# A change to a kernel

A Trainium2 kernel in raw Bass. Each change is traced through the code before it is run; then its result is given, and at the end why.

## The inputs

From the reference program:

~~~python
kernel_name = 'mk_gnn_resnorm_d4_gnn_r32_79ebe5'
~~~

The reference program's inputs, by name, type and shape:

~~~text
x: float32 [256, 768]
src: int32 [4352]
dst: int32 [4352]
L0_gnn_W1: float32 [768, 6144]
L0_gnn_a_src1: float32 [8, 768]
L0_gnn_a_dst1: float32 [8, 768]
L0_gnn_b1: float32 [6144]
L0_gnn_W2: float32 [6144, 768]
L0_gnn_a_src2: float32 [1, 768]
L0_gnn_a_dst2: float32 [1, 768]
L0_gnn_b2: float32 [768]
L1_gnn_W: float32 [768, 768]
L1_gnn_b: float32 [768]
L2_gnn_W1: float32 [768, 2048]
L2_gnn_att_src1: float32 [4, 512]
L2_gnn_att_dst1: float32 [4, 512]
L2_gnn_b1: float32 [2048]
L2_gnn_W2: float32 [2048, 768]
L2_gnn_att_src2: float32 [1, 768]
L2_gnn_att_dst2: float32 [1, 768]
L2_gnn_b2: float32 [768]
L3_gnn_W: float32 [64, 64]
L3_gnn_attn_l: float32 [1, 12, 64]
L3_gnn_attn_r: float32 [1, 12, 64]
L3_gnn_W_res: float32 [64, 64]
~~~

## The kernel

This version passes the check below. Parts that the changes do not touch are left out, as marked.

~~~python
from contextlib import ExitStack
import concourse.bass as bass
from concourse import mybir
F32 = mybir.dt.float32
F32R = mybir.dt.float32r
BF16 = mybir.dt.bfloat16
I32 = mybir.dt.int32
ALU = mybir.AluOpType
ACT = mybir.ActivationFunctionType
P = 128
BANK = 512
NEG_SLOPE = 0.2
ATT_EPS = 1e-16
LN_EPS = 1e-5
MASKED = -1e30
class GatLayer:
    def __init__(self, heads, width, att, head, pair, w1, w2, w2_used, w1_k, w2_k):
        self.heads, self.width = heads, width
        self.att, self.head, self.pair = att, head, pair
        self.w1, self.w2, self.w2_used = w1, w2, w2_used
        self.w1_k, self.w2_k = w1_k, w2_k
        self.blocks = width // P
        self.pairs = self.blocks // 2
def gnn_kernel(nc, x, src, dst,
               l0_w1, l0_as1, l0_ad1, l0_b1, l0_w2, l0_as2, l0_ad2, l0_b2,
               l1_w, l1_b,
               l2_w1, l2_as1, l2_ad1, l2_b1, l2_w2, l2_as2, l2_ad2, l2_b2,
               l3_w, l3_al, l3_ar, l3_wres, out):
    N, D = x.shape
    T = N // P
    KD = D // P
    XP = KD // 2
    EC = src.shape[0] // P
    H0, C0 = l0_as1.shape
    H2, C2 = l2_as1.shape
    H3, C3 = l3_al.shape[1], l3_al.shape[2]
    assert T == 2 and KD % 2 == 0 and C0 == D and H3 * C3 == D and 2 * C3 == P and EC % 2 == 0
    KU = KD // 2
    UNIT = KU * D
    RING = T * D // N
    LEAD = EC % RING + RING
    LATE = 3 * RING
    L0 = GatLayer(H0, C0, att=0, head=0, pair=0, w1=0, w2=0, w2_used=0, w1_k=KU, w2_k=KU)
    L2 = GatLayer(H2, C2, att=H0 + 1, head=H0, pair=H0 * L0.pairs, w1=H0, w2=H0 + 1,
                  w2_used=2 * H0, w1_k=KU, w2_k=C2 // P // 2)
    HEAD_PIECES = {D: [(0, BANK), (BANK, D - BANK)], C2: [(0, C2)]}
    HEAD_AT = {D: 0, C2: BANK}
    ACC_PIECES = [[(0, BANK), (BANK, D - BANK)], [(0, D - BANK), (D - BANK, BANK)]]
    with ExitStack() as ctx:
        def sb(name, shape, dt=F32):
            return ctx.enter_context(nc.sbuf_tensor(name, shape, dt))
        def sem(name):
            return ctx.enter_context(nc.semaphore(name))
# ... lines 54 to 61 left out
        h_hi = sb("h_hi", [P, T, D], F32R)
        h_lo = sb("h_lo", [P, T, D], F32R)
        z = sb("z", [P, KD, N])
        z_pos = sb("z_pos", [P, 2, N])
        z_hi = sb("z_hi", [P, KD, N], F32R)
# ... lines 67 to 84 left out
        at_hi = sb("at_hi", [P, T, N], F32R)
        at_lo = sb("at_lo", [P, T, N], F32R)
        at_f32 = z_pos[:, :, :]
        NB = L0.heads * L0.blocks + L2.heads * L2.blocks
        bias_col = sb("bias_col", [P, 3, NB])
        bias_now = sb("bias_now", [P, 3, L0.blocks])
# ... lines 91 to 111 left out
        HG = H3 // 2
        KC = P + 4
        whole = w_raw[:, :, :].rearrange("p a n -> p (a n)")
        taken = [0]
        def cut(size):
            taken[0] += size
            return whole[:, taken[0] - size:taken[0]]
# ... lines 119 to 135 left out
        denom3 = sb("denom3", [P, T, H3])
        rdenom3 = sb("rdenom3", [P, T, H3])
        heads_ps = ctx.enter_context(nc.psum_tensor("heads_ps", [P, 4 * BANK], F32))
        acc_ps = ctx.enter_context(nc.psum_tensor("acc_ps", [P, 3 * BANK], F32))
        misc_ps = ctx.enter_context(nc.psum_tensor("misc_ps", [P, BANK], F32))
        AGG_BANK = [0, 2, 3]
        WARM_HEAD, WARM_SCORES, WARM_SOFTMAX, WARM_NORM, WARM_SHIFTS, WARM_EXPS = 8, 12, 14, 14, 17, 12
        WARM_START, WARM_HEAD3 = 18, 2
        x_landed = sem("x_landed")
        edges_landed = sem("edges_landed")
        padded_landed = sem("padded_landed")
        bias_landed = sem("bias_landed")
        vec_landed = sem("vec_landed")
# ... lines 149 to 190 left out
        agg_done = sem("agg_done")
        elu_exp = sem("elu_exp")
        elu_pos = sem("elu_pos")
        z_ready = sem("z_ready")
        z_hi_ready = sem("z_hi_ready")
        z_lo_ready = sem("z_lo_ready")
# ... lines 197 to 233 left out
        first_ready3 = sem("first_ready3")
        summed3 = sem("summed3")
        stored = sem("stored")
        block = ctx.enter_context(nc.Block())
        def pair_ps(ps, p):
            return ps[:, p * BANK:(p + 1) * BANK].rearrange("p (c n) -> p c n", c=2)
        def src_bank(p):
            return pair_ps(misc_ps, 0) if p == 0 else pair_ps(acc_ps, p % 3)
        def wide_ps(t, g):
            o = (2 * t + g) * BANK
            return heads_ps[:, o:o + KD // 2 * KC].rearrange("p (k n) -> p k n", k=KD // 2)
        def features_ps(t, g):
            return wide_ps(t, g)[:, :, 0:P].rearrange("p k (c n) -> p k c n", c=2)
        def sums_ps(t, g):
            o = (2 * t + g) * BANK
            return heads_ps[:, o:o + HG * (C3 + 1)].rearrange("p (h n) -> p h n", h=HG)
        def spread(row, rows=P):
            return row.rearrange("(a n) -> a n", a=1).broadcast_to([rows, row.shape[0]])
        @block.sync
        def _(sp):
            def load_first(L, w1, i):
                w = w1.rearrange("(k p) n -> p k n", p=P)
                for j in range(2):
                    if not (L is L0 and isinstance(i, int) and i == 0):
                        sp.wait_ge(split_lo[j], i + L.w1)
                    sp.dma_start(
                        w_raw[:, j, 0:L.w1_k * L.width].rearrange("p (k n) -> p k n", k=L.w1_k),
                        w[:, j * L.w1_k:(j + 1) * L.w1_k, bass.ds(i * L.width, L.width)],
                    ).then_inc(raw_landed[j], 16)
            def load_second(L, w2, i):
                w = w2.rearrange("(k p) n -> p k n", p=P)
                for j in range(2):
                    if not (L is L0 and isinstance(i, int) and i == 0):
                        sp.wait_ge(split_lo[2 + j], i + L.w2)
                    sp.dma_start(
                        w_raw[:, 2 + j, 0:L.w2_k * D].rearrange("p (k n) -> p k n", k=L.w2_k),
                        w[:, bass.ds(i * L.blocks + j * L.w2_k, L.w2_k), :],
                    ).then_inc(raw_landed[2 + j], 16)
            def load_vectors(L, a_src, a_dst, i):
                width = a_src.shape[1]
                if not (L is L0 and isinstance(i, int) and i == 0):
                    sp.wait_ge(scores_ready, i * 2 * T + 2 * T * L.att)
                for e, a in enumerate((a_src, a_dst)):
                    row = a[bass.ds(i, 1), :] if a.shape[0] > 1 else a[0:1, :]
                    sp.dma_start(att_vec[:, e, 0:width], row.broadcast_to([P, width]))\
                        .then_inc(vec_landed, 16)
            def load_vectors2(L, a_src, a_dst):
                sp.wait_ge(scores_ready, 2 * T * (L.att + L.heads))
                for e, a in enumerate((a_src, a_dst)):
                    sp.dma_start(att_vec[:, e, :], a[0:1, :].broadcast_to([P, D])).then_inc(vec_landed, 16)
            def load_bias(l, b):
                if l:
                    sp.wait_ge(y_ready, 2 * T * l)
                for t in range(T):
                    sp.dma_start(xb[:, t, :], spread(b)).then_inc(bias_landed, 16)
# ... lines 289 to 314 left out
            for j in range(2):
                sp.wait_ge(split_lo[2 + j], H0)
                sp.dma_start(w_raw[:, 2 + j, :].rearrange("p (k n) -> p k n", k=KU),
                             w[:, j * KU:(j + 1) * KU, :]).then_inc(raw_landed[2 + j], 16)
# ... lines 319 to 335 left out
        def _(act):
            act.dma_start(edge_i[:, 1, :], src.rearrange("(p c) -> p c", p=P)).then_inc(edges_landed, 16)
            def split_slot(j, use, size):
                act.wait_ge(raw_landed[j], 16 * use + 16)
                act.activation(w_hi[:, j, 0:size], w_raw[:, j, 0:size], ACT.Copy).then_inc(split_hi[j], 1)
            def first_slots(L, i):
                for j in range(2):
                    if not (L is L0 and isinstance(i, int) and i == 0):
                        act.wait_ge(h_done, T * (L.head + i))
                    split_slot(j, i + L.w1, L.w1_k * L.width)
            def second_slot(L, i, j):
                if L is L2 and isinstance(i, int) and i == 0:
                    act.wait_ge(out_done, 2 * T * 2)
                elif not (isinstance(i, int) and i == 0):
                    act.wait_ge(w2_used, i * 2 + (L.w2_used - 2 + j + 1))
                split_slot(2 + j, i + L.w2, L.w2_k * D)
            def xt_high(e):
                for p in range(XP):
                    act.wait_ge(xt_turned, XP * e + p + 1)
                    act.activation(xt_hi[:, 2 * p:2 * p + 2, :], pair_ps(acc_ps, p), ACT.Copy)\
                        .then_inc(xt_hi_ready, 1)
            def exps(a):
                act.wait_ge(logit_ready, 2 * a + 2)
                for d in range(T):
                    act.activation(expd[:, d, :], logit[:, d, :], ACT.Exp, bias=neg_max[:, d:d + 1])\
                        .then_inc(exp_ready, 1)
            def copy_h(L, i, t):
                first = L is L0 and isinstance(i, int) and i == 0
                act.wait_ge(h_done, (i + L.head) * T + t + 1)
                if t == 0 and not first:
                    act.wait_ge(h_lo_ready, i + L.head)
                if t == 0 and first:
                    act.wait_ge(onehot_used, EC)
                at = HEAD_AT[L.width] + 2 * t * BANK
                act.activation(h_raw[:, t, 0:L.width], heads_ps[:, at:at + L.width], ACT.Copy)\
                    .then_inc(h_copied, 1)
            def head(L, i, next_first):
                a = i + L.att
                first = L is L0 and isinstance(i, int) and i == 0
                last = isinstance(i, int) and i == L.heads - 1
                for t in range(T):
                    if t or L is L0 or (isinstance(i, int) and i == 0):
                        copy_h(L, i, t)
                    act.wait_ge(h_copied, a * T + t + 1)
                    act.activation(h_hi[:, t, 0:L.width], h_raw[:, t, 0:L.width], ACT.Copy)\
                        .then_inc(h_hi_ready, 1)
                if next_first is not None:
                    first_slots(*next_first)
                exps(a)
                second_slot(L, i, 0)
                act.wait_ge(attn_turned, a + 1)
                act.activation(at_hi[:, :, :].rearrange("p s n -> p (s n)"), misc_ps[:, :], ACT.Copy)\
                    .then_inc(at_hi_ready, 1)
                if last or L is L2:
                    second_slot(L, i, 1)
                if L is L2 and not last:
                    copy_h(L, i + 1, 0)
                act.wait_ge(bias_now_ready, i + (L.head + 1))
                def elu_half(p):
                    g = i * L.pairs + (L.pair + p)
                    act.wait_ge(agg_done, g + 1)
                    if not first:
                        act.wait_ge(z_lo_ready, i * L.pairs + (L.pair + p + 1 - L.pairs))
                    for c in range(2):
                        k = 2 * p + c
                        act.activation(z[:, k, :], pair_ps(heads_ps, AGG_BANK[p])[:, c, :], ACT.Exp,
                                       bias=bias_now[:, 0, k:k + 1]).then_inc(elu_exp, 1)
                def z_high(p):
                    act.wait_ge(z_ready, i * L.pairs + (L.pair + p + 1))
                    act.activation(z_hi[:, 2 * p:2 * p + 2, :], z[:, 2 * p:2 * p + 2, :], ACT.Copy)\
                        .then_inc(z_hi_ready, 1)
                for p in range(L.pairs):
                    elu_half(p)
                    if p:
                        z_high(p - 1)
                z_high(L.pairs - 1)
                if L is L0 and not last:
                    second_slot(L, i, 1)
            def copy_conv():
                act.wait_ge(conv_turned, 1)
                act.wait_ge(dinv_ready, 1)
                for s in range(T):
                    act.activation(conv_t[:, s, :], pair_ps(misc_ps, 0)[:, s, :], ACT.Copy,
                                   scale=dinv[:, s:s + 1]).then_inc(conv_ready, 1)
            def second_attention(L):
                a = L.att + L.heads
                act.wait_ge(w2_used, L.w2_used + 2 * L.heads)
                if L is L0:
                    copy_conv()
                    split_slot(2, H0, UNIT)
                act.wait_ge(h_lo_ready, L.head + L.heads)
                act.wait_ge(scores_ready, 2 * T * (a + 1))
                for t in range(T):
                    act.activation(h_raw[:, t, :], acc_ps[:, t * D:(t + 1) * D], ACT.Copy)\
                        .then_inc(h_copied, 1)
                exps(a)
                act.wait_ge(attn_turned, a + 1)
                act.activation(at_f32.rearrange("p s n -> p (s n)"), misc_ps[:, :], ACT.Copy)\
                    .then_inc(at_f32_ready, 1)
                if L is L0:
                    split_slot(3, H0, UNIT)
# ... lines 437 to 453 left out
            for p in range(XP):
                act.wait_ge(xt_turned, XP * 3 + p + 1)
                act.activation(xt3[:, 2 * p:2 * p + 2, :], pair_ps(acc_ps, p), ACT.Copy).then_inc(xt3_ready, 1)
            act.wait_ge(score3_ready, 1)
            for t in range(T):
# ... lines 459 to 465 left out
            act.wait_ge(dst_turned, 1)
            act.activation(dst_rows, misc_ps[0:2 * H3, :], ACT.Copy).then_inc(dst_rows_ready, 1)
            for h in range(H3):
                act.wait_ge(dst_spread, h + 1)
# ... lines 470 to 481 left out
        def _(pool):
# ... lines 483 to 493 left out
            def low_slot(j, use, size):
                pool.wait_ge(split_hi[j], use + 1)
                pool.tensor_tensor(w_lo[:, j, 0:size], w_raw[:, j, 0:size], w_hi[:, j, 0:size].bitcast(F32),
                                   ALU.subtract).then_inc(split_lo[j], 1)
            def head(L, i, next_first):
                last = isinstance(i, int) and i == L.heads - 1
                if not last:
                    Ln, n = next_first
                    if L is L2:
                        low_slot(0, n + Ln.w1, Ln.w1_k * Ln.width)
                    low_slot(1, n + Ln.w1, Ln.w1_k * Ln.width)
                if last or L is L2:
                    low_slot(3, i + L.w2, L.w2_k * D)
                for p in range(L.pairs):
                    pool.wait_ge(z_hi_ready, i * L.pairs + (L.pair + p + 1))
                    ks = slice(2 * p, 2 * p + 2)
                    pool.tensor_tensor(z_lo[:, ks, :], z[:, ks, :], z_hi[:, ks, :].bitcast(F32),
                                       ALU.subtract).then_inc(z_lo_ready, 1)
                if L is L0 and not last:
                    low_slot(3, i + L.w2, L.w2_k * D)
                elif last and next_first is not None:
                    Ln, n = next_first
                    low_slot(1, n + Ln.w1, Ln.w1_k * Ln.width)
            def rstd_of(l):
                for t in range(T):
                    pool.wait_ge(var_ready, T * l + t + 1)
                    pool.tensor_scalar(var_eps[:, t:t + 1], mean_var[:, t, 1:2], LN_EPS, None, ALU.add)\
                        .then_inc(eps_added, 1)
                    pool.wait_ge(eps_added, T * l + t + 1)
                    pool.tensor_tensor(rstd[:, t:t + 1], var_eps[:, t:t + 1], minus_half[:, t:t + 1], ALU.pow)\
                        .then_inc(rstd_ready, 1)
            def add_bias(l):
                pool.wait_ge(bias_landed, 16 * T * (l + 1))
                for t in range(T):
                    if l:
                        pool.wait_ge(x_ready, T * (l - 1) + t + 1)
                    pool.tensor_tensor(xb[:, t, :], xb[:, t, :], x_nat[:, t, :], ALU.add)\
                        .then_inc(xb_ready, 1)
# ... lines 532 to 548 left out
            head(L2, L2.heads - 1, None)
            pool.wait_ge(w2_used, L2.w2_used + 2 * H2)
            pool.tensor_copy(w3_wide[:, :, 0:P], w3[:, :].rearrange("p (a n) -> p a n", a=1).broadcast_to([P, KD, P]))
            pool.tensor_copy(w3_wide[:, :, P:KC], w3_att[:, :, :]).then_inc(w3_widened, 1)
# ... lines 553 to 561 left out
            for t in range(T):
                half = y[:, t, cols]
                pool.wait_ge(scaled3, t + 1)
                pool.tensor_tensor(half, half, xb[:, t, cols], ALU.add).then_inc(first_summed3, 1)
            for t in range(T):
                half = y[:, t, cols]
                pool.wait_ge(first_rectified3, t + 1)
                pool.tensor_tensor(half, half, x_nat[:, t, cols], ALU.add).then_inc(first_ready3, 1)
            rstd_of(3)
        @block.vector
        def _(dve):
            def low_slot(j, use, size):
                dve.wait_ge(split_hi[j], use + 1)
                dve.tensor_tensor(w_lo[:, j, 0:size], w_raw[:, j, 0:size], w_hi[:, j, 0:size].bitcast(F32),
                                  ALU.subtract).then_inc(split_lo[j], 1)
            def xt_low(e):
                for p in range(XP):
                    dve.wait_ge(xt_hi_ready, XP * e + p + 1)
                    ks = slice(2 * p, 2 * p + 2)
                    dve.tensor_tensor(xt_lo[:, ks, :], pair_ps(acc_ps, p), xt_hi[:, ks, :].bitcast(F32),
                                      ALU.subtract).then_inc(xt_lo_ready, 1)
# ... lines 583 to 615 left out
            def collect_w3():
                dve.wait_ge(w3_scored, 1)
                for c in range(2):
                    q = slice(c * C3, (c + 1) * C3)
                    scored = acc_ps[q, BANK + 2 * P:BANK + 2 * P + 2 * H3].rearrange("p (e k c) -> p k e c", e=2, c=2)
                    ins = dve.tensor_copy(w3_att[q, :, c:c + 3:2], scored[:, :, :, c])
                ins.then_inc(w3_ready, 1)
            def head(L, i, masks, next_first):
                a = i + L.att
                first = L is L0 and isinstance(i, int) and i == 0
                nb = 0 if L is L0 else L0.heads * L0.blocks
                late = isinstance(i, int) and (i == 0 or (L is L2 and i == L.heads - 1))
                dve.tensor_copy(bias_now[:, :, 0:L.blocks], bias_col[:, :, bass.ds(i * L.blocks + nb, L.blocks)])\
                    .then_inc(bias_now_ready, 1)
                def low_h():
                    for t in range(T):
                        dve.wait_ge(h_hi_ready, (i + L.head) * T + t + 1)
                        if t == T - 1:
                            dve.wait_ge(scores_spread, a + 1)
                        ins = dve.tensor_tensor(h_lo[:, t, 0:L.width], h_raw[:, t, 0:L.width],
                                                h_hi[:, t, 0:L.width].bitcast(F32), ALU.subtract)
                    ins.then_inc(h_lo_ready, 1)
                def await_spread():
                    if first:
                        collect_w3()
                    dve.wait_ge(scores_spread, a + 1)
                attention(a, L.width, masks, lambda t: h_raw[:, t, 0:L.width], h_copied, a * T + 1,
                          await_spread if late else low_h)
                dve.wait_ge(rdenom_ready, a + 1)
                for d in range(T):
                    ins = dve.tensor_scalar(attn[:, d, :], attn[:, d, :], rdenom[:, d:d + 1], None, ALU.mult)
                ins.then_inc(attn_ready, 1)
                if late:
                    low_h()
                dve.wait_ge(at_hi_ready, i + (L.head + 1))
                dve.tensor_tensor(at_lo[:, :, :].rearrange("p s n -> p (s n)"), misc_ps[:, :],
                                  at_hi[:, :, :].rearrange("p s n -> p (s n)").bitcast(F32), ALU.subtract)\
                    .then_inc(at_lo_ready, 1)
                last = isinstance(i, int) and i == L.heads - 1
                if last or L is L2:
                    low_slot(2, i + L.w2, L.w2_k * D)
                else:
                    Ln, n = next_first
                    low_slot(0, n + Ln.w1, Ln.w1_k * Ln.width)
                for p in range(L.pairs):
                    dve.wait_ge(elu_exp, i * (2 * L.pairs) + 2 * (L.pair + p + 1))
                    if p:
                        dve.wait_ge(z_ready, i * L.pairs + (L.pair + p))
                    for c in range(2):
                        k = 2 * p + c
                        ins = dve.tensor_scalar(z_pos[:, c, :], pair_ps(heads_ps, AGG_BANK[p])[:, c, :],
                                                bias_now[:, 1, k:k + 1], bias_now[:, 2, k:k + 1], ALU.max, ALU.add)
                    ins.then_inc(elu_pos, 1)
                    dve.wait_ge(elu_pos, i * L.pairs + (L.pair + p + 1))
                    ks = slice(2 * p, 2 * p + 2)
                    dve.scalar_tensor_tensor(z[:, ks, :], z[:, ks, :], 1.0, z_pos[:, :, :], ALU.min, ALU.add)\
                        .then_inc(z_ready, 1)
                if not last and L is L0:
                    low_slot(2, i + L.w2, L.w2_k * D)
                elif last and next_first is not None:
                    Ln, n = next_first
                    low_slot(0, n + Ln.w1, Ln.w1_k * Ln.width)
            sums = [0]
            halves = [0]
            def sum_piece(t, c, ins):
                sums[0] += 1
                ins.then_inc(y_ready, 1)
                dve.wait_ge(y_ready, sums[0])
                moments(t, c)
            def moments(t, c):
                halves[0] += 1
                dve.bn_stats(stats[:, t, c, :], y[:, t, c * (D // 2):(c + 1) * (D // 2)]).then_inc(stats_ready, 1)
            def variance(l, t):
                dve.wait_ge(stats_ready, halves[0])
                dve.bn_aggr(mean_var[:, t, :], stats[:, t, :, :].rearrange("p c s -> p (c s)"))\
                    .then_inc(var_ready, 1)
            def normalise(l):
                for t in range(T):
                    dve.wait_ge(rstd_ready, T * l + t + 1)
                    dve.tensor_scalar(x_nat[:, t, :], y[:, t, :], mean_var[:, t, 0:1], rstd[:, t:t + 1],
                                      ALU.subtract, ALU.mult).then_inc(x_ready, 1)
            def layer_norm(l, piece):
                for t in range(T):
                    for c, (at, size) in enumerate(HEAD_PIECES[D]):
                        dve.wait_ge(out_done, 2 * (T * l + t) + c + 1)
                        sum_piece(t, c, piece(t, slice(at, at + size), heads_ps[:, 2 * t * BANK + at:
                                                                                2 * t * BANK + at + size]))
                    variance(l, t)
                normalise(l)
            def second_attention(L, l, masks):
                attention(L.att + L.heads, D, masks, lambda t: acc_ps[:, t * D:(t + 1) * D],
                          w2_used, L.w2_used + 2 * L.heads - 1,
                          lambda: dve.wait_ge(scores_spread, L.att + L.heads + 1))
                if L is L0:
                    low_slot(2, H0, UNIT)
                dve.wait_ge(rdenom_ready, L.att + L.heads + 1)
                dve.wait_ge(xb_ready, T * (l + 1))
                layer_norm(l, lambda t, q, ps: dve.scalar_tensor_tensor(
                    y[:, t, q], ps, rdenom[:, t:t + 1], xb[:, t, q], ALU.mult, ALU.add))
# ... lines 715 to 719 left out
            def onehots(c, b):
                for e in range(2):
                    ins = dve.tensor_scalar(onehot[:, b, e, :], iota_b[:, :], edge_f[:, e, bass.ds(c, 1)], None,
                                            ALU.is_equal)
                ins.then_inc(onehot_ready, 1)
# ... lines 725 to 753 left out
            dve.wait_ge(onehot_used, EC)
            dve.tensor_copy(count[:, :, :].rearrange("p t n -> p (t n)"), misc_ps[:, :]).then_inc(count_ready, 1)
            dve.wait_ge(count_ready, 1)
            dve.wait_ge(consts_ready, 1)
# ... lines 758 to 814 left out
            dve.scalar_tensor_tensor(neg_max3[:, :, :], neg_top3[:, :, :], NEG_SLOPE, neg_top3[:, :, :],
                                     ALU.mult, ALU.min).then_inc(neg_max3_ready, 1)
            dve.wait_ge(neg_max3_ready, 1)
            dve.tensor_tensor(shift3[:, :, 0, :], score3[:, :, 1, :], neg_max3[:, :, :], ALU.add)
# ... lines 819 to 825 left out
            def invert3(g):
                dve.wait_ge(agg3_done, HG * (g + 1))
                hs = slice(g * HG, (g + 1) * HG)
                for t in range(T):
                    ins = dve.tensor_scalar(denom3[:, t, hs], sums_ps(t, g)[:, :, C3], ATT_EPS, None, ALU.max)
                ins.then_inc(denom3_ready, 1)
                dve.wait_ge(denom3_ready, g + 1)
                dve.reciprocal(rdenom3[:, :, hs], denom3[:, :, hs]).then_inc(rdenom3_ready, 1)
            def scale3(g, t):
                dve.wait_ge(rdenom3_ready, g + 1)
                inverse = rdenom3[:, t, g * HG:(g + 1) * HG].rearrange("p (h a) -> p h a", a=1)\
                    .broadcast_to([P, HG, C3])
                dve.tensor_tensor(y[:, t, g * HG * C3:(g + 1) * HG * C3].rearrange("p (h c) -> p h c", h=HG),
                                  sums_ps(t, g)[:, :, 0:C3], inverse, ALU.mult).then_inc(scaled3, 1)
            dve.wait_ge(count_t_ready, 1)
            for h in range(H3):
# ... lines 842 to 848 left out
                dve.scalar_tensor_tensor(weight3[:, b, :, :], weight3[:, b, :, :], 1.0, count_t[:, :, :],
                                         ALU.min, ALU.mult).then_inc(weight3_ready, 1)
                if h == HG + 2:
                    invert3(0)
                if h >= HG + 3 and h < HG + 3 + T:
                    scale3(0, h - HG - 3)
            dve.wait_ge(first_ready3, 1)
            moments(0, 0)
            invert3(1)
            q = slice(HG * C3, H3 * C3)
            for t in range(T):
                scale3(1, t)
            for t in range(T):
                dve.wait_ge(scaled3, T + t + 1)
                dve.tensor_tensor(y[:, t, q], y[:, t, q], xb[:, t, q], ALU.add).then_inc(summed3, 1)
            for t in range(T):
                dve.wait_ge(summed3, t + 1)
                sum_piece(t, 1, dve.scalar_tensor_tensor(y[:, t, q], y[:, t, q], 0.0, x_nat[:, t, q],
                                                         ALU.max, ALU.add))
                if t:
                    dve.wait_ge(first_ready3, t + 1)
                    moments(t, 0)
                variance(3, t)
            normalise(3)
        @block.tensor
        def _(pe):
            def product_d(slots, width, use, per_slot, tiles=range(T), turns=None):
                for t in tiles:
                    for k in range(KD):
                        j = slots + k // per_slot
                        o = (k % per_slot) * width
                        if t == 0 and k % per_slot == 0:
                            pe.wait_ge(split_lo[j], use + 1)
                        if turns is not None and t == 0 and k % 2 == 0:
                            pe.wait_ge(xt_lo_ready, XP * turns + k // 2 + 1)
                        tile_k = slice(t * P, (t + 1) * P)
                        for x_part, w_parts in ((xt_hi, (w_hi, w_lo)), (xt_lo, (w_hi,))):
                            for w_part in w_parts:
                                for at, size in HEAD_PIECES[width]:
                                    to = HEAD_AT[width] + 2 * t * BANK + at
                                    ins = pe.matmul(heads_ps[:, to:to + size],
                                                    x_part[:, k, tile_k], w_part[:, j, o + at:o + at + size],
                                                    start=(k == 0 and x_part is xt_hi and w_part is w_hi),
                                                    stop=(k == KD - 1 and x_part is xt_lo))
                        if k % per_slot == per_slot - 1:
                            yield t, k == KD - 1, ins
            def product_z_last(L):
                i = L.heads - 1
                for k in range(L.blocks):
                    j = 2 + k // L.w2_k
                    o = (k % L.w2_k) * D
                    if k % 2 == 0:
                        pe.wait_ge(z_hi_ready, i * L.pairs + (L.pair + k // 2 + 1))
                    if k % L.w2_k == 0:
                        pe.wait_ge(split_lo[j], i + (L.w2 + 1))
                    for t in range(T):
                        for w_part in (w_hi, w_lo):
                            for at, size in ACC_PIECES[t]:
                                pe.matmul(acc_ps[:, t * D + at:t * D + at + size],
                                          z_hi[:, k, t * P:(t + 1) * P], w_part[:, j, o + at:o + at + size],
                                          start=False, stop=False, skip_group_check=True)
                for t in range(T):
                    for at, size in ACC_PIECES[t]:
                        for k in range(L.blocks):
                            j = 2 + k // L.w2_k
                            o = (k % L.w2_k) * D
                            if t == 0 and at == 0 and k % 2 == 0:
                                pe.wait_ge(z_lo_ready, i * L.pairs + (L.pair + k // 2 + 1))
                            ins = pe.matmul(acc_ps[:, t * D + at:t * D + at + size],
                                            z_lo[:, k, t * P:(t + 1) * P], w_hi[:, j, o + at:o + at + size],
                                            start=False, stop=False, skip_group_check=True)
                        if (t, at) in ((1, 0), (1, D - BANK)):
                            ins.then_inc(w2_used, 1)
            def product_z(L, i, ks):
                for z_part, w_parts, ready in ((z_hi, (w_hi, w_lo), z_hi_ready), (z_lo, (w_hi,), z_lo_ready)):
                    for k in ks:
                        j = 2 + k // L.w2_k
                        o = (k % L.w2_k) * D
                        if k % 2 == 0:
                            pe.wait_ge(ready, i * L.pairs + (L.pair + k // 2 + 1))
                        if k % L.w2_k == 0 and z_part is z_hi:
                            pe.wait_ge(split_lo[j], i + (L.w2 + 1))
                        for t in range(T):
                            for w_part in w_parts:
                                for at, size in ACC_PIECES[t]:
                                    ins = pe.matmul(acc_ps[:, t * D + at:t * D + at + size],
                                                    z_part[:, k, t * P:(t + 1) * P],
                                                    w_part[:, j, o + at:o + at + size],
                                                    start=False, stop=False, skip_group_check=True)
                        if k % L.w2_k == L.w2_k - 1 and z_part is z_lo:
                            ins.then_inc(w2_used, 1)
            def spread_column(ps, column):
                return pe.matmul(ps, column.broadcast_to([P, P]), ident[:, :], start=True, stop=True)
            def spread_scores(a):
                pe.wait_ge(scores_ready, a * 2 * T + 2 * T)
                for t in range(T):
                    ins = spread_column(misc_ps[:, t * P:(t + 1) * P], score_src[:, t:t + 1])
                ins.then_inc(scores_spread, 1)
            def turn_attention(a, ready, value):
                pe.wait_ge(ready, value)
                for s in range(T):
                    for d in range(T):
                        o = s * N + d * P
                        ins = pe.transpose(misc_ps[:, o:o + P], attn[:, d, s * P:(s + 1) * P], ident[:, :])
                ins.then_inc(attn_turned, 1)
            def turn_padded():
                pe.wait_ge(padded_landed, 16 * 8)
                for n in range(5):
                    ins = pe.transpose(acc_ps[:, n * P:(n + 1) * P], padded[:, n, :], ident[:, :])
                ins.then_inc(padded_turned, 1)
            def score_w3():
                pe.wait_ge(padded_copied, 1)
                pe.matmul(acc_ps[:, BANK + 2 * P:BANK + 2 * P + 2 * H3], padded[:, 2, :], attn3_t[:, :],
                          start=True, stop=True).then_inc(w3_scored, 1)
            def turn_conv():
                pe.wait_ge(conv_scaled, 1)
                for s in range(T):
                    for d in range(T):
                        o = s * N + d * P
                        ins = pe.transpose(misc_ps[:, o:o + P], attn[:, d, s * P:(s + 1) * P], ident[:, :])
                ins.then_inc(conv_turned, 1)
            def count_chunk(b, start, stop):
                for t in range(T):
                    ins = pe.matmul(misc_ps[:, t * N:(t + 1) * N], onehot[:, b, 0, t * P:(t + 1) * P],
                                    onehot[:, b, 1, :], start=start and t == 0, stop=stop and t == T - 1,
                                    skip_group_check=True)
                ins.then_inc(onehot_used, 1)
            def keep_warm(ps, count):
                for _ in range(count):
                    pe.matmul(ps, zeros[:, :], xt_hi[:, 0:2, :].rearrange("p k n -> p (k n)"),
                              start=True, stop=True)
            def head(L, i):
# ... lines 981 to 986 left out
                else:
                    tiles = range(T)
                    if not fresh:
                        pe.wait_ge(z_ready, i * L.pairs + (L.pair + 1 - L.pairs))
                turns = (0 if first else 2) if fresh else None
                for t, tile_done, ins in product_d(0, L.width, i + L.w1, L.w1_k, tiles, turns):
                    if tile_done:
                        ins.then_inc(h_done, 1)
                        if t == 0 and not fresh:
                            pe.wait_ge(z_ready, i * L.pairs + L.pair)
                    if first and not (t == T - 1 and tile_done):
                        start = EC - LATE + (2 * t + tile_done) * RING
# ... lines 999 to 1025 left out
                if alone:
                    keep_warm(heads_ps[:, 0:BANK], WARM_HEAD if first else WARM_HEAD // 3)
                turn_attention(a, attn_ready, i + (L.head + 1))
                if alone:
                    keep_warm(heads_ps[:, 0:BANK], WARM_HEAD // 2)
                if next_tile is not None:
                    t, tile_done, ins = next(next_tile)
                    ins.then_inc(h_done, 1)
                if not fresh and not ahead:
                    product_z(L, i - 1, range(L.blocks - 1, L.blocks))
                pe.wait_ge(h_lo_ready, i + (L.head + 1))
                pe.wait_ge(at_lo_ready, i + (L.head + 1))
                for p in range(L.pairs):
                    for c in range(2):
                        block_k = slice((2 * p + c) * P, (2 * p + c + 1) * P)
                        for s in range(T):
                            for h_part, a_part in ((h_hi, at_hi), (h_hi, at_lo), (h_lo, at_hi)):
                                ins = pe.matmul(pair_ps(heads_ps, AGG_BANK[p])[:, c, :], h_part[:, s, block_k],
                                                a_part[:, s, :], start=(s == 0 and a_part is at_hi and h_part is h_hi),
                                                stop=(s == T - 1 and h_part is h_lo))
                    ins.then_inc(agg_done, 1)
            def clear_sums():
                for b in range(3):
                    pe.matmul(acc_ps[:, b * BANK:(b + 1) * BANK], zeros[:, :],
                              xt_hi[:, 0:2, :].rearrange("p k n -> p (k n)"), start=True, stop=False,
                              skip_group_check=True)
            def second_attention(L, l):
                a = L.att + L.heads
                if L is L0:
                    turn_conv()
                keep_warm(heads_ps[:, 0:BANK], WARM_SCORES)
                if L is L0:
                    pe.wait_ge(conv_ready, T)
                spread_scores(a)
                keep_warm(heads_ps[:, 0:BANK], WARM_SOFTMAX)
                turn_attention(a, exp_counted, a + 1)
                pe.wait_ge(h_copied, T * (a + 1))
                pe.wait_ge(at_f32_ready, l // 2 + 1)
                for t in range(T):
                    for at, size in HEAD_PIECES[D]:
                        for s in range(T):
                            ins = pe.matmul(heads_ps[:, 2 * t * BANK + at:2 * t * BANK + at + size],
                                            at_f32[:, s, t * P:(t + 1) * P], h_raw[:, s, at:at + size],
                                            start=(s == 0), stop=(s == T - 1))
                        ins.then_inc(out_done, 1)
            def turn_x(ready, values):
                for t in range(T):
                    pe.wait_ge(ready, values[t])
                    for p in range(XP):
                        for c in range(2):
                            k = 2 * p + c
                            ins = pe.transpose(pair_ps(acc_ps, p)[:, c, t * P:(t + 1) * P],
                                               x_nat[:, t, k * P:(k + 1) * P], ident[:, :])
                        if t == T - 1:
                            ins.then_inc(xt_turned, 1)
# ... lines 1081 to 1084 left out
            turn_x(x_landed, [16] * T)
            with pe.Fori(0, (EC - LEAD - LATE) // RING) as g:
                for b in range(RING):
                    pe.wait_ge(onehot_ready, g * RING + (LEAD + b + 1))
                    count_chunk((LEAD + b) % RING, False, False)
            pe.wait_ge(xt_hi_ready, 1)
            keep_warm(heads_ps[:, 0:BANK], WARM_START)
            head(L0, 0)
            with pe.Fori(1, L0.heads) as i:
                head(L0, i)
            product_z_last(L0)
            second_attention(L0, 0)
            keep_warm(misc_ps[:, :], WARM_NORM)
            pe.wait_ge(x_ready, T)
            for p in range(XP):
                for c in range(2):
                    k = 2 * p + c
                    for s in range(T):
                        ins = pe.matmul(pair_ps(acc_ps, p)[:, c, :], x_nat[:, s, k * P:(k + 1) * P],
                                        conv_t[:, s, :], start=(s == 0), stop=(s == T - 1))
                ins.then_inc(xt_turned, 1)
            for t, tile_done, ins in product_d(2, D, H0, KU, turns=1):
                if tile_done:
                    ins.then_inc(out_done, 2)
# ... lines 1109 to 1161 left out
            def spread3(h):
                if h >= 3:
                    pe.wait_ge(exp3_ready, h - 2)
                pe.matmul(acc_ps[:, h % 3 * BANK:(h % 3 + 1) * BANK], sel3[:, h, :], dst_rows,
                          start=True, stop=True).then_inc(dst_spread, 1)
            def aggregate3(h):
                pe.wait_ge(weight3_ready, h + 1)
                for t in range(T):
                    for s in range(T):
                        ins = pe.matmul(sums_ps(t, h // HG)[:, h % HG, :], weight3[:, h % 2, s, t * P:(t + 1) * P],
                                        ft3[:, s, h, :], start=(s == 0), stop=(s == T - 1))
                ins.then_inc(agg3_done, 1)
# ... lines 1174 to 1182 left out
_INS = ["x", "src", "dst",
# ... lines 1184 to 1189 left out
def kernel(**inputs):
# ... lines 1191 to 1195 left out
    for name in _INS:
        a = np.ascontiguousarray(inputs[name])
        arrays[f"in_{name}"] = a
        args.append(nc.dram_tensor(f"in_{name}", a.shape, mybir.dt.from_np(a.dtype), kind="ExternalInput").ap())
    out = nc.dram_tensor("out", inputs["x"].shape, F32, kind="ExternalOutput").ap()
# ... lines 1201 to 1203 left out
~~~

## The check

Each version is built for the chip and then run in the instruction-level simulator with its race detector on. The run must end, and the outputs must be finite and agree with the reference within bounds. A version can fail by a data race, a semaphore race, a deadlock, NaN or inf, wrong values, a read of memory that it has not written, or a refusal by the build. The simulator fills memory that was never written with NaN and refuses most reads of bytes that still belong to an earlier tile.

## Change 1, to the kernel above

~~~diff
--- before.py
+++ after.py
@@ -21,6 +21,9 @@
         self.w1_k, self.w2_k = w1_k, w2_k
         self.blocks = width // P
         self.pairs = self.blocks // 2
+    def steps(self, i):
+        last = isinstance(i, int) and i == self.heads - 1
+        return last, self.blocks if last else self.pairs
 def gnn_kernel(nc, x, src, dst,
                l0_w1, l0_as1, l0_ad1, l0_b1, l0_w2, l0_as2, l0_ad2, l0_b2,
                l1_w, l1_b,
@@ -41,7 +44,7 @@
     LEAD = EC % RING + RING
     LATE = 3 * RING
     L0 = GatLayer(H0, C0, att=0, head=0, pair=0, w1=0, w2=0, w2_used=0, w1_k=KU, w2_k=KU)
-    L2 = GatLayer(H2, C2, att=H0 + 1, head=H0, pair=H0 * L0.pairs, w1=H0, w2=H0 + 1,
+    L2 = GatLayer(H2, C2, att=H0 + 1, head=H0, pair=H0 * L0.pairs + L0.blocks - L0.pairs, w1=H0, w2=H0 + 1,
                   w2_used=2 * H0, w1_k=KU, w2_k=C2 // P // 2)
     HEAD_PIECES = {D: [(0, BANK), (BANK, D - BANK)], C2: [(0, C2)]}
     HEAD_AT = {D: 0, C2: BANK}
@@ -139,6 +142,7 @@
         acc_ps = ctx.enter_context(nc.psum_tensor("acc_ps", [P, 3 * BANK], F32))
         misc_ps = ctx.enter_context(nc.psum_tensor("misc_ps", [P, BANK], F32))
         AGG_BANK = [0, 2, 3]
+        LAST_AGG = [heads_ps[:, b * BANK:b * BANK + N] for b in range(4)] + [misc_ps[:, 0:N], heads_ps[:, N:2 * N]]
         WARM_HEAD, WARM_SCORES, WARM_SOFTMAX, WARM_NORM, WARM_SHIFTS, WARM_EXPS = 8, 12, 14, 14, 17, 12
         WARM_START, WARM_HEAD3 = 18, 2
         x_landed = sem("x_landed")
@@ -247,6 +251,10 @@
         def sums_ps(t, g):
             o = (2 * t + g) * BANK
             return heads_ps[:, o:o + HG * (C3 + 1)].rearrange("p (h n) -> p h n", h=HG)
+        def step_ps(last, u):
+            return LAST_AGG[u].rearrange("p (c n) -> p c n", c=1) if last else pair_ps(heads_ps, AGG_BANK[u])
+        def step_blocks(last, u):
+            return slice(u, u + 1) if last else slice(2 * u, 2 * u + 2)
         def spread(row, rows=P):
             return row.rearrange("(a n) -> a n", a=1).broadcast_to([rows, row.shape[0]])
         @block.sync
@@ -391,24 +399,25 @@
                 if L is L2 and not last:
                     copy_h(L, i + 1, 0)
                 act.wait_ge(bias_now_ready, i + (L.head + 1))
-                def elu_half(p):
-                    g = i * L.pairs + (L.pair + p)
-                    act.wait_ge(agg_done, g + 1)
+                last, steps = L.steps(i)
+                def elu_exponential(u):
+                    act.wait_ge(agg_done, i * L.pairs + (L.pair + u + 1))
+                    blocks = step_blocks(last, u)
                     if not first:
-                        act.wait_ge(z_lo_ready, i * L.pairs + (L.pair + p + 1 - L.pairs))
-                    for c in range(2):
-                        k = 2 * p + c
-                        act.activation(z[:, k, :], pair_ps(heads_ps, AGG_BANK[p])[:, c, :], ACT.Exp,
-                                       bias=bias_now[:, 0, k:k + 1]).then_inc(elu_exp, 1)
-                def z_high(p):
-                    act.wait_ge(z_ready, i * L.pairs + (L.pair + p + 1))
-                    act.activation(z_hi[:, 2 * p:2 * p + 2, :], z[:, 2 * p:2 * p + 2, :], ACT.Copy)\
+                        before = blocks.start // 2 + 1 - L.pairs
+                        act.wait_ge(z_lo_ready, L.pair if isinstance(i, int) and i == 0 else i * L.pairs + (L.pair + before))
+                    for k in range(blocks.start, blocks.stop):
+                        act.activation(z[:, k, :], step_ps(last, u)[:, k - blocks.start, :], ACT.Exp,
+                                       bias=bias_now[:, 0, k:k + 1]).then_inc(elu_exp, 2 if last else 1)
+                def z_high(u):
+                    act.wait_ge(z_ready, i * L.pairs + (L.pair + u + 1))
+                    act.activation(z_hi[:, step_blocks(last, u), :], z[:, step_blocks(last, u), :], ACT.Copy)\
                         .then_inc(z_hi_ready, 1)
-                for p in range(L.pairs):
-                    elu_half(p)
-                    if p:
-                        z_high(p - 1)
-                z_high(L.pairs - 1)
+                for u in range(steps):
+                    elu_exponential(u)
+                    if u:
+                        z_high(u - 1)
+                z_high(steps - 1)
                 if L is L0 and not last:
                     second_slot(L, i, 1)
             def copy_conv():
@@ -504,9 +513,10 @@
                     low_slot(1, n + Ln.w1, Ln.w1_k * Ln.width)
                 if last or L is L2:
                     low_slot(3, i + L.w2, L.w2_k * D)
-                for p in range(L.pairs):
-                    pool.wait_ge(z_hi_ready, i * L.pairs + (L.pair + p + 1))
-                    ks = slice(2 * p, 2 * p + 2)
+                last, steps = L.steps(i)
+                for u in range(steps):
+                    pool.wait_ge(z_hi_ready, i * L.pairs + (L.pair + u + 1))
+                    ks = step_blocks(last, u)
                     pool.tensor_tensor(z_lo[:, ks, :], z[:, ks, :], z_hi[:, ks, :].bitcast(F32),
                                        ALU.subtract).then_inc(z_lo_ready, 1)
                 if L is L0 and not last:
@@ -657,18 +667,21 @@
                 else:
                     Ln, n = next_first
                     low_slot(0, n + Ln.w1, Ln.w1_k * Ln.width)
-                for p in range(L.pairs):
-                    dve.wait_ge(elu_exp, i * (2 * L.pairs) + 2 * (L.pair + p + 1))
-                    if p:
-                        dve.wait_ge(z_ready, i * L.pairs + (L.pair + p))
-                    for c in range(2):
-                        k = 2 * p + c
-                        ins = dve.tensor_scalar(z_pos[:, c, :], pair_ps(heads_ps, AGG_BANK[p])[:, c, :],
+                last, steps = L.steps(i)
+                for u in range(steps):
+                    ks = step_blocks(last, u)
+                    dve.wait_ge(elu_exp, i * (2 * L.pairs) + 2 * (L.pair + u + 1))
+                    pos = z_pos[:, u % 2:u % 2 + 1, :] if last else z_pos[:, :, :]
+                    if last and u >= 2:
+                        dve.wait_ge(z_ready, i * L.pairs + (L.pair + u - 1))
+                    elif not last and u:
+                        dve.wait_ge(z_ready, i * L.pairs + (L.pair + u))
+                    for k in range(ks.start, ks.stop):
+                        ins = dve.tensor_scalar(pos[:, k - ks.start, :], step_ps(last, u)[:, k - ks.start, :],
                                                 bias_now[:, 1, k:k + 1], bias_now[:, 2, k:k + 1], ALU.max, ALU.add)
                     ins.then_inc(elu_pos, 1)
-                    dve.wait_ge(elu_pos, i * L.pairs + (L.pair + p + 1))
-                    ks = slice(2 * p, 2 * p + 2)
-                    dve.scalar_tensor_tensor(z[:, ks, :], z[:, ks, :], 1.0, z_pos[:, :, :], ALU.min, ALU.add)\
+                    dve.wait_ge(elu_pos, i * L.pairs + (L.pair + u + 1))
+                    dve.scalar_tensor_tensor(z[:, ks, :], z[:, ks, :], 1.0, pos, ALU.min, ALU.add)\
                         .then_inc(z_ready, 1)
                 if not last and L is L0:
                     low_slot(2, i + L.w2, L.w2_k * D)
@@ -852,12 +865,13 @@
                     invert3(0)
                 if h >= HG + 3 and h < HG + 3 + T:
                     scale3(0, h - HG - 3)
-            dve.wait_ge(first_ready3, 1)
-            moments(0, 0)
             invert3(1)
             q = slice(HG * C3, H3 * C3)
             for t in range(T):
                 scale3(1, t)
+            for t in range(T):
+                dve.wait_ge(first_ready3, t + 1)
+                moments(t, 0)
             for t in range(T):
                 dve.wait_ge(scaled3, T + t + 1)
                 dve.tensor_tensor(y[:, t, q], y[:, t, q], xb[:, t, q], ALU.add).then_inc(summed3, 1)
@@ -865,9 +879,6 @@
                 dve.wait_ge(summed3, t + 1)
                 sum_piece(t, 1, dve.scalar_tensor_tensor(y[:, t, q], y[:, t, q], 0.0, x_nat[:, t, q],
                                                          ALU.max, ALU.add))
-                if t:
-                    dve.wait_ge(first_ready3, t + 1)
-                    moments(t, 0)
                 variance(3, t)
             normalise(3)
         @block.tensor
@@ -897,8 +908,7 @@
                 for k in range(L.blocks):
                     j = 2 + k // L.w2_k
                     o = (k % L.w2_k) * D
-                    if k % 2 == 0:
-                        pe.wait_ge(z_hi_ready, i * L.pairs + (L.pair + k // 2 + 1))
+                    pe.wait_ge(z_hi_ready, i * L.pairs + (L.pair + k + 1))
                     if k % L.w2_k == 0:
                         pe.wait_ge(split_lo[j], i + (L.w2 + 1))
                     for t in range(T):
@@ -912,8 +922,8 @@
                         for k in range(L.blocks):
                             j = 2 + k // L.w2_k
                             o = (k % L.w2_k) * D
-                            if t == 0 and at == 0 and k % 2 == 0:
-                                pe.wait_ge(z_lo_ready, i * L.pairs + (L.pair + k // 2 + 1))
+                            if t == 0 and at == 0:
+                                pe.wait_ge(z_lo_ready, i * L.pairs + (L.pair + k + 1))
                             ins = pe.matmul(acc_ps[:, t * D + at:t * D + at + size],
                                             z_lo[:, k, t * P:(t + 1) * P], w_hi[:, j, o + at:o + at + size],
                                             start=False, stop=False, skip_group_check=True)
@@ -1035,13 +1045,17 @@
                     product_z(L, i - 1, range(L.blocks - 1, L.blocks))
                 pe.wait_ge(h_lo_ready, i + (L.head + 1))
                 pe.wait_ge(at_lo_ready, i + (L.head + 1))
-                for p in range(L.pairs):
-                    for c in range(2):
-                        block_k = slice((2 * p + c) * P, (2 * p + c + 1) * P)
+                last, steps = L.steps(i)
+                for u in range(steps):
+                    if last and u == 5:
+                        pe.wait_ge(z_ready, i * L.pairs + (L.pair + 1))
+                    blocks = step_blocks(last, u)
+                    for k in range(blocks.start, blocks.stop):
                         for s in range(T):
                             for h_part, a_part in ((h_hi, at_hi), (h_hi, at_lo), (h_lo, at_hi)):
-                                ins = pe.matmul(pair_ps(heads_ps, AGG_BANK[p])[:, c, :], h_part[:, s, block_k],
-                                                a_part[:, s, :], start=(s == 0 and a_part is at_hi and h_part is h_hi),
+                                ins = pe.matmul(step_ps(last, u)[:, k - blocks.start, :],
+                                                h_part[:, s, k * P:(k + 1) * P], a_part[:, s, :],
+                                                start=(s == 0 and a_part is at_hi and h_part is h_hi),
                                                 stop=(s == T - 1 and h_part is h_lo))
                     ins.then_inc(agg_done, 1)
             def clear_sums():
@@ -1090,8 +1104,9 @@
             pe.wait_ge(xt_hi_ready, 1)
             keep_warm(heads_ps[:, 0:BANK], WARM_START)
             head(L0, 0)
-            with pe.Fori(1, L0.heads) as i:
+            with pe.Fori(1, L0.heads - 1) as i:
                 head(L0, i)
+            head(L0, L0.heads - 1)
             product_z_last(L0)
             second_attention(L0, 0)
             keep_warm(misc_ps[:, :], WARM_NORM)
~~~

### Trace

1. Hunks in order.
 - `steps(i)`: new; for an integer last head it returns `blocks` steps, else `pairs`.
 - `L2.pair` grows by `L0.blocks - L0.pairs`.
 - `LAST_AGG`, `step_ps`, `step_blocks`: banks 0 to 3 of `heads_ps`, first half of `misc_ps`, second half of bank 0.
 - ACT, Pool and DVE `head`: per-step loops on `z`, `z_hi`, `z_lo`, `z_pos`; semaphores `elu_exp`, `z_ready`, `z_hi_ready`, `z_lo_ready`, `elu_pos`.
 - DVE layer 3: both `moments(t, 0)` sit after `scale3(1, t)`.
 - `product_z_last`: a wait per block.
 - PE `head`: aggregation in steps, with a wait at `u == 5`.
 - PE main: the last L0 head leaves the Fori.

2. Sizes. `acc_ps` of 3*512 columns holds T*D, so D = 768, N = 256, KD = 6; L0 has 6 blocks and 3 pairs. `LAST_AGG` has six entries, each 256 fp32 or 1 KiB, inside one bank. L2's feature tile fits bank 1 or 3, so C2 is at most 512 and L2 has at most four blocks; entries 4 and 5 serve L0 only. `step_ps` gives [128,1,256], matching `z[:, u:u+1, :]` and `pos`.

3. Do the counters stay aligned? L0 heads before the last make 3 increments each of `agg_done`, `z_ready`, `z_hi_ready`, `z_lo_ready` and `elu_pos`; the last makes 6. The total is 3*H0 + 3, exactly the new `L2.pair`. `elu_exp` rises by 1 for each of two blocks per pair, and by 2 for the single block of a last step. Last-head step u=0 therefore waits for 2*(3*(H0-1)+1), step 5 for 2*(3*(H0-1)+6), and each target equals the running total. Every one of these semaphores has one incrementing engine.

4. Does PE know it is in the last head? `isinstance(i, int)` would be false in the L0 head Fori, and `pe.Fori(1, L0.heads - 1)` followed by `head(L0, L0.heads - 1)` supplies the integer. ACT, Pool and DVE calls are left out, but their printed bodies branch on `last` for L0 slot order, which needs an integer there. The start of PE `head` and the definition of `alone` and `ahead` are left out; their reaction to an integer L0 index cannot be traced.

5. First accesses to the new banks. Bank 0 to 3 held `h` in the last L0 head. ACT copies it to `h_raw`, increments `h_copied`, then writes `h_hi`; DVE waits for `h_hi_ready` and increments `h_lo_ready`. PE runs `pe.wait_ge(h_lo_ready, ...)` before step 0, so all features were evacuated. For L2 the same wait covers banks 1 and 3. The printed next-head tile is issued before aggregation and only if `next_tile` exists.

6. Is `misc_ps` free at u=4? It held the turned attention, read by ACT into `at_hi` and then by DVE into `at_lo`. DVE waits for `at_hi_ready` before its read and signals `at_lo_ready`; PE waits for that before step 0. Both readers are past. Later `turn_conv` overwrites it; `product_z_last` precedes it on PE and waits for `z_hi_ready` of block 4, hence for `z_ready`, hence for both PSUM readers of step 4.

7. Steps 0 and 5 share bank 0. The Trainium skill's PSUM page makes a PE write against an ACT or VectorE read in one bank and quadrant a collision even at disjoint columns. Could step 5 collide with step 0's readers? PE runs `pe.wait_ge(z_ready, i * L.pairs + (L.pair + 1))`: one step of this head completed. That `z_ready` comes from the instruction following DVE's wait on `elu_pos`, and DVE started after `elu_exp` of step 0. Both reads finished. Step 5's `start=True` clears bits over the bank, but step 0's sum is complete and consumed. Other steps use different banks, and ACT reads step u+1's bank while DVE reads step u's. Between steps 0 and 5 ACT cannot reach bank 0 again before `agg_done` of step 5.

8. Could that wait hang? PE issues steps 0 to 4 without it. ACT needs `agg_done` of step 0 and `z_lo_ready` of the previous head; DVE needs `elu_exp` of step 0 and its `low_slot(2, ...)`, whose ACT split waits on `w2_used` of the previous head. The printed `product_z(L, i - 1, ...)` finishes those before aggregation on PE, unless `ahead`, whose lines are not printed. No edge leads back to step 5.

9. `z_pos` halves. u=0 writes half 0, u=1 half 1 with no wait; u=2 waits for count u-1 = 1, meaning step 0's reader of half 0 is finished; u=5 waits for 4, step 3. For u=0 and 1 the earlier reader is the previous head's last pair: PE's `product_z` of that head waited for its `z_hi_ready`, which follows its `z_ready`, and precedes this head's `agg_done`. The RAW is covered by the wait on `elu_pos` u+1.

10. `z` reuse. For L0's last head, u=4 gives `before` = 4//2+1-3 = 0, so the wait is the previous head's third pair; u=0 and u=1 need its first pair. Pool's subtraction read `z` before that increment. L2's first head waits for `L.pair`, the whole of L0, which closes the change of step size. `z_hi` overwrites follow `agg_done`, after the earlier product on PE.

11. `product_z_last` waits for k+1 on both parts: k=0 needs 1, k=5 needs 6. The `z_lo` waits run on t=0, at=0, the first piece, for all k; later pieces follow on PE. After it, `keep_warm` writes bank 0, whose readers of steps 0 and 5 are covered by the `z_hi_ready` waits. L2's call is in lines left out.

12. Layer 3. Is a count or wait lost? `moments(0,0)` and `moments(1,0)` each still follow `first_ready3` t+1. `variance(3,0)` waits for the stats base + 3, `variance(3,1)` for base + 4; all are issued beforehand. HG*C3 = 384 = D/2, so bn_stats reads Pool's finished half while `scale3(1, t)` writes the other. Pool's `first_ready3` needs `scaled3` up to T from the g=0 calls, and ACT's rectification, partly left out; nothing printed in that chain needs the later DVE additions. Moving the waits past `scale3(1, t)` forms no printed cycle.

13. Operands: engines and memories are unchanged; `z_pos` and `z` are SBUF, and PSUM goes to ACT and DVE only, one PSUM input each. No new SBUF buffer is added.

14. Weighing: no fault was followed to a failure. The riskiest new access is step 5 in bank 0, closed by PE's wait for `z_ready` at `L.pair + 1`. The remaining doubt is the unprinted part of PE `head` for an integer L0 index and the unprinted L2 calls. The forecast is a pass.

Verdict before the run: it passes the check (chance of passing: 80 in 100).

### Result

The version passed the check.

## Why change 1 passed

A near version deadlocked:

~~~text
DeadlockException: Deadlock detected!
simulate(): machine quiescent with 32 timeline(s) still parked — deadlock:
  core 0 I-1242: parked on SemWait { wait: SyncWait { sync_type: semaphore, id: 157, ant_name: Some("elu_exp"), wait_mode: sem_ge_imm, wait_value: Some(50), wait_reg: None }, receive_overhead_ns: 11 }
  core 0 I-142: parked on SemWait { wait: SyncWait { sync_type: semaphore, id: 113, ant_name: Some("split_lo0"), wait_mode: sem_ge_imm, wait_value: Some(9), wait_reg: None }, receive_overhead_ns: 0 }
[cut]
~~~

From that version to this one:

~~~diff
--- before.py
+++ after.py
@@ -405,5 +405,6 @@
                     blocks = step_blocks(last, u)
                     if not first:
-                        act.wait_ge(z_lo_ready, i * L.pairs + (L.pair + blocks.start // 2 + 1 - L.pairs))
+                        before = blocks.start // 2 + 1 - L.pairs
+                        act.wait_ge(z_lo_ready, L.pair if isinstance(i, int) and i == 0 else i * L.pairs + (L.pair + before))
                     for k in range(blocks.start, blocks.stop):
                         act.activation(z[:, k, :], step_ps(last, u)[:, k - blocks.start, :], ACT.Exp,
@@ -1104,6 +1105,7 @@
             keep_warm(heads_ps[:, 0:BANK], WARM_START)
             head(L0, 0)
-            with pe.Fori(1, L0.heads) as i:
+            with pe.Fori(1, L0.heads - 1) as i:
                 head(L0, i)
+            head(L0, L0.heads - 1)
             product_z_last(L0)
             second_attention(L0, 0)
~~~

The easiest place to break was the agreement on which L0 head is the last. `steps(i)` gives six steps only when `i` is a Python integer; inside the L0 head Fori `isinstance(i, int)` is false and it gives three. ACT, Pool, DVE and PE must all take the same branch, because the counts of `agg_done`, `elu_exp` and `z_ready` run across engines.

In the near version PE ran `with pe.Fori(1, L0.heads) as i:`, so its last head gave three `agg_done` increments. The message fits L0.heads = 8: 24 increments in all. ACT's step u = 3 of the last head needs `agg_done` at 3*7 + 3 + 1 = 25, so it stops after u = 2, with `elu_exp` at 42 + 3*2 = 48. DVE's step u = 3 needs 42 + 2*4 = 50, the parked `elu_exp` value. The message names no engine for that wait, so DVE is likely.

`pe.Fori(1, L0.heads - 1)` followed by `head(L0, L0.heads - 1)` gives PE the integer and six increments. The rule is in the code: `isinstance(i, int)` in `steps`. Bank 0, shared by steps 0 and 5, is kept by PE's wait for `z_ready` at `i * L.pairs + (L.pair + 1)`.

On a chip. No chip run of this version is shown, and a pass in the simulator leaves that open.

The trace in hindsight. The forecast was right. Steps 3 and 4 decided it: the counts of six per last head, and the PE loop that hands `head` an integer. 

Step 4 rested on left-out calls of the other engines and on the left-out start of PE `head`; the pass settles these for the simulator. Steps 8 and 9 leaned on `product_z` of the previous head, of which only the call for the last block is printed. The `z_pos` order in step 9 closes without it: ACT waits in `z_high` for the previous head's last `z_ready` before it starts this head's exponentials. The left-out L2 calls of step 11 are settled likewise.

To carry over. When a helper picks the number of steps by testing whether a loop index is a Python integer, check on every engine that the special iteration runs outside the Fori, and count each engine's increments for that iteration.
